# Column one-hots for the counting matmuls moved from VectorE to GpSimd, with the wait for finished cells moved to ScalarE

A Trainium2 kernel in raw Bass, reviewed for correctness before it was run.

## The reference

~~~python
import numpy as np
import jax
import jax.numpy as jnp
def _softmax(x, axis=-1):
    return jax.nn.softmax(x, axis=axis)
def _gelu(x):
    return jax.nn.gelu(x, approximate=True)
def _silu(x):
    return jax.nn.silu(x)
def _sigmoid(x):
    return jax.nn.sigmoid(x)
def _layernorm(x, axis=-1, eps=1e-05):
    m = jnp.mean(x, axis=axis, keepdims=True)
    v = jnp.var(x, axis=axis, keepdims=True)
    return (x - m) / jnp.sqrt(v + eps)
def _scatter_add(tgt, idx, src, axis=0):
    return tgt.at[idx].add(src)
def _segment_sum(src, seg, n):
    return jax.ops.segment_sum(src, seg, n)
kernel_name = 'mk_gps_d1_gnn_r8_e2f42a'
def setup_inputs(seed: int=0):
    np.random.seed(seed)
    _w = jnp.asarray
    def _rec_inputs():
        import jax
        import jax.numpy as jnp
        _gk = jax.random.key(seed)
        x = -0.0003713 + 1 * jax.random.normal(jax.random.fold_in(_gk, 1), (6250, 256), jnp.float32)
        src = jax.random.randint(jax.random.fold_in(_gk, 2), (200000,), 0, 6250, jnp.int32)
        dst = jnp.minimum((6250 * jax.random.uniform(jax.random.fold_in(_gk, 3), (200000,)) ** 2.0).astype(jnp.int32), 49999)
        _o = jnp.argsort(dst, stable=True)
        src = src[_o]
        dst = dst[_o]
        return (x, src, dst)
    x, src, dst = _rec_inputs()
    def _L0_gnn_setup():
        import jax, jax.numpy as jnp
        import numpy as np
        N = 6250
        E = 200000
        D = 256
        H = 256
        EPS = 1e-05
        def _gnn_layer(x, row, col, W, b, g, beta):
            n = x.shape[0]
            neigh = x[col]
            agg = jax.ops.segment_sum(neigh, row, num_segments=n)
            deg = jax.ops.segment_sum(jnp.ones((row.shape[0],), x.dtype), row, num_segments=n)
            deg = jnp.maximum(deg, 1.0)[:, None]
            h = (x + agg / deg) @ W.T + b
            mu = jnp.mean(h, axis=-1, keepdims=True)
            var = jnp.mean(jnp.square(h - mu), axis=-1, keepdims=True)
            hn = (h - mu) * jax.lax.rsqrt(var + EPS) * g + beta
            return jax.nn.silu(hn)
        key = jax.random.key(seed)
        ks = jax.random.split(key, 12)
        x = jax.random.normal(ks[0], (N, D), dtype=jnp.float32)
        edge_index = jax.random.randint(ks[1], (2, E), 0, N, dtype=jnp.int32)
        s0 = 1.0 / np.sqrt(D)
        s1 = 1.0 / np.sqrt(H)
        W0 = jax.random.uniform(ks[2], (H, D), jnp.float32, -s0, s0)
        b0 = jax.random.uniform(ks[3], (H,), jnp.float32, -s0, s0)
        g0 = jnp.ones((H,), jnp.float32)
        beta0 = jnp.zeros((H,), jnp.float32)
        W1 = jax.random.uniform(ks[4], (H, H), jnp.float32, -s1, s1)
        b1 = jax.random.uniform(ks[5], (H,), jnp.float32, -s1, s1)
        g1 = jnp.ones((H,), jnp.float32)
        beta1 = jnp.zeros((H,), jnp.float32)
        return {'x': x, 'edge_index': edge_index, 'W0': W0, 'b0': b0, 'g0': g0, 'beta0': beta0, 'W1': W1, 'b1': b1, 'g1': g1, 'beta1': beta1}
    _L0_gnn_all = _L0_gnn_setup()
    _L0_gnn_in = {k: v for k, v in _L0_gnn_all.items() if k in ('W0', 'b0', 'g0', 'beta0', 'W1', 'b1', 'g1', 'beta1')}
    del _L0_gnn_all
    def _L0_mix_setup():
        import jax, jax.numpy as jnp
        import numpy as np
        HEADS, DIM_HEAD = (8, 64)
        EPS = 1e-05
        def instance_norm(t):
            mu = jnp.mean(t, axis=-1, keepdims=True)
            var = jnp.mean((t - mu) ** 2, axis=-1, keepdims=True)
            return (t - mu) * jax.lax.rsqrt(var + EPS)
        key = jax.random.key(seed)
        k1, k2, k3, k4 = jax.random.split(key, 4)
        B, N, D = (8, 1024, 256)
        inner = HEADS * DIM_HEAD
        x = jax.random.normal(k1, (B, N, D), jnp.float32)
        w_qkv = jax.random.normal(k2, (3 * inner, D), jnp.float32) / np.sqrt(D).astype(np.float32)
        w_out = jax.random.normal(k3, (D, inner), jnp.float32) / np.sqrt(inner).astype(np.float32)
        b_out = 0.01 * jax.random.normal(k4, (D,), jnp.float32)
        return {'x': x, 'w_qkv': w_qkv, 'w_out': w_out, 'b_out': b_out}
    _L0_mix_all = _L0_mix_setup()
    _L0_mix_in = {k: v for k, v in _L0_mix_all.items() if k in ('w_qkv', 'w_out', 'b_out')}
    del _L0_mix_all
    def _L0_ffn_setup():
        import math
        import jax, jax.numpy as jnp
        import numpy as np
        CAPACITY_FACTOR = 1.25
        TOP_K = 2
        LN_EPS = 1e-05
        def _layer_norm(x, gamma, beta):
            mu = jnp.mean(x, axis=-1, keepdims=True)
            var = jnp.var(x, axis=-1, keepdims=True)
            return (x - mu) * jax.lax.rsqrt(var + LN_EPS) * gamma + beta
        key = jax.random.key(seed)
        ks = jax.random.split(key, 4)
        B, S, D, F, E = (8, 512, 256, 512, 8)
        x = jax.random.normal(ks[0], (B, S, D), dtype=jnp.float32)
        Wr = jax.random.normal(ks[1], (D, E), dtype=jnp.float32) / np.sqrt(D)
        br = jnp.zeros((E,), jnp.float32)
        W1 = jax.random.normal(ks[2], (E, D, F), dtype=jnp.float32) / np.sqrt(D)
        b1 = jnp.zeros((E, F), jnp.float32)
        W2 = jax.random.normal(ks[3], (E, F, D), dtype=jnp.float32) / np.sqrt(F)
        b2 = jnp.zeros((E, D), jnp.float32)
        gamma = jnp.ones((D,), jnp.float32)
        beta = jnp.zeros((D,), jnp.float32)
        return {'x': x, 'Wr': Wr, 'br': br, 'W1': W1, 'b1': b1, 'W2': W2, 'b2': b2, 'gamma': gamma, 'beta': beta}
    _L0_ffn_all = _L0_ffn_setup()
    _L0_ffn_in = {k: v for k, v in _L0_ffn_all.items() if k in ('Wr', 'br', 'W1', 'b1', 'W2', 'b2', 'gamma', 'beta')}
    del _L0_ffn_all
    return {'x': x, 'src': src, 'dst': dst, 'L0_gnn_W0': _L0_gnn_in['W0'], 'L0_gnn_b0': _L0_gnn_in['b0'], 'L0_gnn_g0': _L0_gnn_in['g0'], 'L0_gnn_beta0': _L0_gnn_in['beta0'], 'L0_gnn_W1': _L0_gnn_in['W1'], 'L0_gnn_b1': _L0_gnn_in['b1'], 'L0_gnn_g1': _L0_gnn_in['g1'], 'L0_gnn_beta1': _L0_gnn_in['beta1'], 'L0_mix_w_qkv': _L0_mix_in['w_qkv'], 'L0_mix_w_out': _L0_mix_in['w_out'], 'L0_mix_b_out': _L0_mix_in['b_out'], 'L0_ffn_Wr': _L0_ffn_in['Wr'], 'L0_ffn_br': _L0_ffn_in['br'], 'L0_ffn_W1': _L0_ffn_in['W1'], 'L0_ffn_b1': _L0_ffn_in['b1'], 'L0_ffn_W2': _L0_ffn_in['W2'], 'L0_ffn_b2': _L0_ffn_in['b2'], 'L0_ffn_gamma': _L0_ffn_in['gamma'], 'L0_ffn_beta': _L0_ffn_in['beta']}
def reference(x, src, dst, L0_gnn_W0, L0_gnn_b0, L0_gnn_g0, L0_gnn_beta0, L0_gnn_W1, L0_gnn_b1, L0_gnn_g1, L0_gnn_beta1, L0_mix_w_qkv, L0_mix_w_out, L0_mix_b_out, L0_ffn_Wr, L0_ffn_br, L0_ffn_W1, L0_ffn_b1, L0_ffn_W2, L0_ffn_b2, L0_ffn_gamma, L0_ffn_beta):
    import jax
    import jax.numpy as jnp
    def _L0_gnn_ref(x, edge_index, W0, b0, g0, beta0, W1, b1, g1, beta1):
        import jax, jax.numpy as jnp
        import numpy as np
        N = 6250
        E = 200000
        D = 256
        H = 256
        EPS = 1e-05
        def _gnn_layer(x, row, col, W, b, g, beta):
            n = x.shape[0]
            neigh = x[col]
            agg = jax.ops.segment_sum(neigh, row, num_segments=n)
            deg = jax.ops.segment_sum(jnp.ones((row.shape[0],), x.dtype), row, num_segments=n)
            deg = jnp.maximum(deg, 1.0)[:, None]
            h = (x + agg / deg) @ W.T + b
            mu = jnp.mean(h, axis=-1, keepdims=True)
            var = jnp.mean(jnp.square(h - mu), axis=-1, keepdims=True)
            hn = (h - mu) * jax.lax.rsqrt(var + EPS) * g + beta
            return jax.nn.silu(hn)
        row, col = (edge_index[0], edge_index[1])
        x = _gnn_layer(x, row, col, W0, b0, g0, beta0)
        x = _gnn_layer(x, row, col, W1, b1, g1, beta1)
        return x
    def _L0_mix_ref(x, w_qkv, w_out, b_out):
        import jax, jax.numpy as jnp
        import numpy as np
        HEADS, DIM_HEAD = (8, 64)
        EPS = 1e-05
        def instance_norm(t):
            mu = jnp.mean(t, axis=-1, keepdims=True)
            var = jnp.mean((t - mu) ** 2, axis=-1, keepdims=True)
            return (t - mu) * jax.lax.rsqrt(var + EPS)
        B, N, _ = x.shape
        H, Dh = (HEADS, DIM_HEAD)
        qkv = jnp.einsum('bnd,ed->bne', x, w_qkv)
        q, k, v = jnp.split(qkv, 3, axis=-1)
        def to_heads(t):
            return t.reshape(B, N, H, Dh).transpose(0, 2, 1, 3)
        q, k, v = (to_heads(q), to_heads(k), to_heads(v))
        k = instance_norm(k)
        v = instance_norm(v)
        dots = jnp.einsum('bhnd,bhne->bhde', k, v)
        out = jnp.einsum('bhnd,bhde->bhne', q, dots) / N
        out = out.transpose(0, 2, 1, 3).reshape(B, N, H * Dh)
        return jnp.einsum('bne,de->bnd', out, w_out) + b_out
    def _L0_ffn_ref(x, Wr, br, W1, b1, W2, b2, gamma, beta):
        import math
        import jax, jax.numpy as jnp
        import numpy as np
        CAPACITY_FACTOR = 1.25
        TOP_K = 2
        LN_EPS = 1e-05
        def _layer_norm(x, gamma, beta):
            mu = jnp.mean(x, axis=-1, keepdims=True)
            var = jnp.var(x, axis=-1, keepdims=True)
            return (x - mu) * jax.lax.rsqrt(var + LN_EPS) * gamma + beta
        B, S, D = x.shape
        E = Wr.shape[1]
        N = B * S
        K = TOP_K
        logits = jnp.mean(x, axis=1) @ Wr + br
        routing_weights = jax.nn.softmax(logits, axis=-1)
        capacity = float(math.ceil(N * CAPACITY_FACTOR / E))
        expected_loads = routing_weights.sum(axis=0) * (N / B)
        scale = jnp.where(expected_loads > capacity, capacity / expected_loads, 1.0)
        routing_weights = jax.nn.softmax(routing_weights * scale, axis=-1)
        rw_tok = jnp.broadcast_to(routing_weights[:, None, :], (B, S, E)).reshape(N, E)
        top_w, top_i = jax.lax.top_k(rw_tok, K)
        top_w = jax.nn.softmax(top_w, axis=-1)
        xf = x.reshape(N, D)
        h = jax.nn.gelu(jnp.einsum('nd,edf->enf', xf, W1) + b1[:, None, :], approximate=False)
        y = jnp.einsum('enf,efd->end', h, W2) + b2[:, None, :]
        w_dense = jnp.zeros((N, E), x.dtype).at[jnp.arange(N)[:, None], top_i].add(top_w)
        out = jnp.einsum('ne,end->nd', w_dense, y).reshape(B, S, D)
        out = _layer_norm(out + x, gamma, beta)
        return out
    edge_index = jnp.stack([src, dst])
    xn = _layernorm(x, axis=-1)
    x = x + _L0_gnn_ref(xn, edge_index, L0_gnn_W0, L0_gnn_b0, L0_gnn_g0, L0_gnn_beta0, L0_gnn_W1, L0_gnn_b1, L0_gnn_g1, L0_gnn_beta1) + _L0_mix_ref(xn[None], L0_mix_w_qkv, L0_mix_w_out, L0_mix_b_out)[0]
    x = x + _L0_ffn_ref(_layernorm(x, axis=-1)[None], L0_ffn_Wr, L0_ffn_br, L0_ffn_W1, L0_ffn_b1, L0_ffn_W2, L0_ffn_b2, L0_ffn_gamma, L0_ffn_beta)[0]
    return x
_drawn_inputs = setup_inputs
def setup_inputs(seed=0):
    import zlib
    import numpy as np
    out = dict(_drawn_inputs(seed))
    spreads = {'L0_gnn_g0': (1.0, 0.2),
     'L0_gnn_beta0': (0.0, 0.1),
     'L0_gnn_g1': (1.0, 0.2),
     'L0_gnn_beta1': (0.0, 0.1),
     'L0_ffn_br': (0.0, 0.1),
     'L0_ffn_b1': (0.0, 0.393),
     'L0_ffn_b2': (0.0, 0.271),
     'L0_ffn_gamma': (1.0, 0.2),
     'L0_ffn_beta': (0.0, 0.1)}
    factors = {'L0_mix_b_out': 7.99}
    for name, (base, spread) in spreads.items():
        noise = np.random.default_rng([zlib.crc32(name.encode()), seed]).standard_normal(out[name].shape)
        drawn = base * np.exp(spread * noise) if base else spread * noise
        out[name] = jnp.asarray(drawn.astype(out[name].dtype))
    for name, factor in factors.items():
        out[name] = (out[name] * factor).astype(out[name].dtype)
    return out
~~~

## The kernel before

This version passed the check below.

Parts that the change does not touch are left out, as marked.

~~~python
from contextlib import ExitStack
import concourse.bass as bass
from concourse import mybir
F32 = mybir.dt.float32
F16 = mybir.dt.float16
BF16 = mybir.dt.bfloat16
I32 = mybir.dt.int32
U16 = mybir.dt.uint16
ALU = mybir.AluOpType
ACT = mybir.ActivationFunctionType
AX = mybir.AxisListType
P = 128
N = 6250
E = 200000
D = 256
DC = D // P
NT = 50
LAST = N // P
RB = LAST + 1
EC = 1564
NP = NT // 2
XW = 2 * D + 2
HEADS, DH = 8, 64
PAIRS = HEADS // 2
INNER = HEADS * DH
NE, F = 8, 512
FJ = 2 * F // P
EPS = 1e-5
X_SCALE = 2048.0
CAP = float(-(-N * 5 // (4 * NE)))
LG_W = 11
W = 1 << LG_W
LG_P = 7
LG_I = LG_W + LG_P
MARK = 1 << 30
ROW_SH, COL_SH, CB_SH = 20, 13, 7
GR = 512
NRG = -(-RB * P // GR)
NCB = RB
G = NRG * NCB
CELL_SH, KC_SH = 16, 9
PAD_NODE = NRG * GR
PADKEY = MARK | (G + 1) << CELL_SH
CELLS = RB << ROW_SH
HEAVY = NT - 1
HALF = NT // 2
CH = W // P
NCH = -(-E // P)
CONSTS = 14 + 8
STEPS = -(-(NCH + G - 1) // 4) * 4
NG = STEPS // 4
PB = [0, 128, 512, 1024, 1536, 2048, STEPS]
CW = 7
NBK = 4
RSLOTS = 8
IOTA = 640
assert W * P >= P * EC and RB <= 49 and G + 1 < 1 << 10 and NCB % CW == 0 and G < IOTA
assert NP % 4 == 1 and NP > 9 and RB == NT - 1 and N <= NCB * P and PAD_NODE >= RB * P
ROUNDS = 2 * LG_P
ROW_WINDOWS, FIRST_TICK, WINDOW_TICKS = 12, 18, 4
WINDOWS = [2] * ROW_WINDOWS + [0, 3, 0, 3, 0, 3, 1, 3, 1, 3, 2, 3, 2, 2]
WSTART = [sum(WINDOWS[:w]) for w in range(len(WINDOWS) + 1)]
assert WSTART[-1] == NT and len(WINDOWS) == ROW_WINDOWS + ROUNDS
def window_of(t):
    return next(w for w in range(len(WINDOWS)) if t < WSTART[w + 1])
def loaded(nc, ap, engine, most):
    return nc.values_load_multi_w_load_instructions(
        ap, engines=(engine,), min_val=1, max_val=most,
# ... lines 69 to 71 left out
M_AT, HEAVY_AT, WMAX_AT, SCALES_AT = 2, 22, 48, 132
OUT_AT = {**{140 + 8 * i: i for i in range(10)}, **{260 + 8 * i: 10 + i for i in range(11)},
          **{388 + 8 * i: 21 + i for i in range(4)}}
TABLE_AT = {424 + 5 * i: i for i in range(NP)}
PIECE_AT = {PB[q] // 4 - 31: q for q in range(1, len(PB) - 1)}
assert len(OUT_AT) == len(TABLE_AT) == NP and max(TABLE_AT) + 2 < NG
SPILL_AT = {n + 9: p for n, p in OUT_AT.items()}
XIN_AT = {n + 13: p + 2 for n, p in OUT_AT.items() if p + 2 < NP}
WRITE_AT = {n + 2: p for n, p in TABLE_AT.items()}
WLOAD_AT = {HEAVY_AT + 18: 0, **{WMAX_AT + 10 * k + 2: k + 1 for k in range(4)}}
REST_AT = 200
class Chain:
    def __init__(self, eng, sem):
        self.eng, self.sem, self.n, self.at = eng, sem, 0, 0
    def link(self, ins):
        ins.then_inc(self.sem, 1)
        self.n += 1
        self.eng.wait_ge(self.sem, self.at + self.n)
        if not isinstance(self.at, int):
            self.eng.nop(nofuse=True)
# ... lines 92 to 114 left out
def gps_layer(nc, x, src, dst, w0, b0, g0, be0, w1, b1, g1, be1, wq, wkv, wo, bo,
              wr, br, fw1, fb1, fw2, fb2, ga, be, out):
    ctx = ExitStack()
    with ctx:
        def sb(name, shape, dt=F32):
            return ctx.enter_context(nc.sbuf_tensor(name, shape, dt))
        def sem(name):
            return ctx.enter_context(nc.semaphore(name))
        counts = nc.dram_tensor("counts", [CELLS, 1], F16, kind="Internal").ap()
        spill = nc.dram_tensor("residual", [NT * P, D], F32, kind="Internal").ap()
        table = [nc.dram_tensor(f"table{n}", [NT * P, 2 * D], F16, kind="Internal").ap() for n in range(2)]
        slabs = counts.rearrange("(r w) o -> r (w o)", w=1 << COL_SH)
        rest = nc.dram_tensor("remainders", [RB << 2 * CB_SH, 1], F16, kind="Internal").ap()
        rests = rest.rearrange("(r w) o -> r (w o)", w=P)
        outer = sb("outer", [P, NT * XW // 2])
        xn = sb("xn", [P, NT * D])
        tabs = sb("tabs", [P, NT * XW // 2])
        ringf = sb("ring", [P, NT * P])
        big = sb("big", [P, 4096])
        xT = [sb(f"xT{b}", [P, 2 * D]) for b in range(2)]
        val = sb("val", [P, 4 * D], F16)
        stats = sb("stats", [P, NT * 6])
        mv = sb("mv", [P, NT * 2])
# ... lines 138 to 153 left out
        heavy = sb("heavy", [P, 8])
        hval = sb("heavy_value", [P, 2], F16)
        fsc = sb("product_scales", [P, 16])
        zsc = sb("z_scales", [P, 2])
        xs, res = outer[:, 0:NT * D], tabs[:, 0:NT * D]
        xtab = [b[:, :].bitcast(F16).rearrange("p (t c) -> p t c", c=XW) for b in (tabs, outer)]
        mean_acc = val[:, :].bitcast(F32)[:, 0:2 * D]
        e_src, e_dst = xn[:, 0:EC].bitcast(I32), xn[:, EC:2 * EC].bitcast(I32)
        e_t1, e_t2 = xn[:, 2 * EC:3 * EC].bitcast(I32), xn[:, 3 * EC:4 * EC].bitcast(I32)
        sort = [ringf[:, 0:W], ringf[:, W:2 * W]]
        zero_t = ringf[:, 6144:6208].bitcast(F16)
        chunk1 = ringf[:, 6208:6224]
        shift = ringf[:, 6272:6400]
        sgn = small[:, 302:304]
        iota16 = val[:, 0:IOTA]
        ones16, minus64 = val[:, IOTA:IOTA + 1], val[0:1, 656:784]
        place = val[0:1, 784:792].bitcast(U16)
        iota_c = outer[:, 11520:12032].bitcast(F16).rearrange("p (c k) -> p c k", k=8)
        field_i = [None, ringf[:, 2 * W:3 * W].bitcast(I32), outer[:, 7616:9664].bitcast(I32)]
        fields = outer[:, 0:3456].bitcast(F16).rearrange("p (a k e) -> p a k e", a=3, e=P)
        diff = outer[:, 4352:7616].bitcast(F16).rearrange("p (a k e) -> p a k e", a=3, e=P)
        chunk_end = outer[:, 12032:12049]
        chunk_end_q = outer[:, 12052:12069]
        cell_of = outer[:, 12072:12088]
        past = outer[:, 0:4352].bitcast(F16).rearrange("p (k t) -> p k t", t=512)
        upto = ringf[:, 0:5120].bitcast(F16).rearrange("p (k g) -> p k g", g=IOTA)
        row_v = outer[:, 7616:8640].rearrange("p (b t) -> p b t", b=2)
        col_v = outer[:, 8640:9152].bitcast(F16).rearrange("p (b t) -> p b t", b=2)
        cell1 = outer[0:1, 9664:10176].bitcast(U16).rearrange("p (b t) -> p b t", b=2)
        ends = outer[0:1, 10176:10496].bitcast(U16)
        step_bank = outer[0:1, 12384:12640].bitcast(U16)
        words = outer[0:1, 12640:12704].bitcast(U16).rearrange("p (b t) -> p b t", b=2)
        xin = [outer[:, 10496 + n * 512:10496 + (n + 1) * 512] for n in range(2)]
        hot_c = ringf[:, 0:1024].bitcast(F16).rearrange("p (b c k) -> p b c k", b=2, k=8)
        hot_r = [ringf[:, 1024 + n * 256:1280 + n * 256].bitcast(F16) for n in range(6)]
        hot_r += [outer[:, 9152 + n * 256:9408 + n * 256].bitcast(F16) for n in range(2)]
        held = ringf[:, 2560:6144].bitcast(F16).rearrange("p (b q c r) -> p b q c r", b=2, q=GR // P, r=P)
        hkeys = tabs[:, 0:W]
        h_a, h_b = tabs[:, 2048:4096], tabs[:, 4096:6144]
        eq = tabs[:, 6144:6144 + W // 2 + 1].bitcast(F16)
        quarter = tabs[:, 7200:7200 + W // 2].bitcast(F16)
        last = tabs[:, 8224:8224 + W // 2].bitcast(F16)
        vh = tabs[:, 9248:9248 + W // 2].bitcast(F16)
        r_first, r_eq = tabs[0:1, 10272:10400], tabs[0:1, 10400:10529]
        r_len, r_full, r_end = tabs[0:1, 10529:10657], tabs[0:1, 10657:10785], tabs[0:1, 10785:10914]
        carry = small[:, 300:301]
        hk = heavy[:, 0:1]
        h_cell, h_node, h_tmp, h_part = (heavy[:, n:n + 1].bitcast(I32) for n in (1, 2, 3, 4))
        h_f = small[:, 286:298]
        h_step = small[:, 272:284]
        wkv_s = tabs[:, 2048:4096]
        wq_s = tabs[:, 4096:5120]
        wo_s = tabs[:, 5120:6144]
        kv = [tabs[:, 6144 + n * 1024:6144 + (n + 1) * 1024] for n in range(4)]
        kv_sq = [tabs[:, 0:1024], tabs[:, 1024:2048], ringf[:, 4096:5120], ringf[:, 5120:6144]]
        kv_of = kv[0]
        m_s = tabs[:, 10240:11264]
        dots_s = tabs[:, 11264:11776]
        zeros = tabs[:, 11776:12288]
        fw_all = tabs[:, 2048:6144]
        g_s = big[:, 0:512]
        gw = [big[:, 512:1024], big[:, 1024:1536]]
        gvec = [(big[:, 1536:1792], big[:, 1792:2048]), (big[:, 2048:2304], big[:, 2304:2560])]
        fw1_in, fw2_in = ringf[:, 0:2048], ringf[:, 2048:4096]
        w1p = big[:, 0:2048].bitcast(F16).rearrange("p (h c) -> p h c", h=2)
        w2p = big[:, 2048:4096].bitcast(F16).rearrange("p (h c) -> p h c", h=2)
        xfp = xtab[1]
        hid = [ringf[:, 4096 + n * 512:4096 + (n + 1) * 512] for n in range(2)]
        hp = ringf[:, 0:2048].bitcast(F16).rearrange("p (s h c) -> p s h c", s=4, h=2)
        gab, beb = fvec[:, 0:D], fvec[:, D:2 * D]
        brow = [big[:, 2560:2816], big[:, 2816:3072]]
        b2two = xT[0][:, :]
        gwp = [w.bitcast(F16).rearrange("p (h c) -> p h c", h=2) for w in gw]
        bparts = [brow[l].bitcast(BF16) for l in range(2)]
        borow, b2row = big[0:1, 3072:3328], b2two[:, 0:D]
        stage = [big[:, 3328:3840], big[:, 0:512]]
        xTs = [t[:, :].bitcast(F16).rearrange("p (h c) -> p h c", h=2) for t in xT]
        slab = [ringf[:, n * 1600:(n + 1) * 1600].bitcast(F16).rearrange("p (c r) -> p c r", r=P) for n in range(4)]
        iota_b = small[:, 50:100]
        mean_all, var_all = mv[:, 0:NT], mv[:, NT:2 * NT]
        mean_s, mean_row = ringf[:, 0:D], ringf[0:1, D:2 * D]
        ps = ctx.enter_context(nc.psum_tensor("banks", [P, 4096], F32))
        bank = [ps[:, n * 512:(n + 1) * 512] for n in range(8)]
        def stats_of(n, b, q):
            k = n // 2 * 48 + b * 24
# ... lines 239 to 257 left out
        def both(ap):
            return ap.unsqueeze(1).to_broadcast([P, 2, D])
        def tile(buf, t, n=1):
            return buf[:, bass.ds(t * D, n * D)]
        s_edges, s_w, s_wmix = sem("edges_in"), sem("weights_in"), sem("mix_weights_in")
        s_x = sem("x_in")
        s_const = sem("constants")
        s_pre = sem("pool_steps")
        s_zt, s_zeroed, s_junk, s_padk = sem("zero_tile"), sem("remainders_cleared"), sem("quarters"), sem("pad_keys")
        s_rows, s_turned, s_evict = sem("rows_sorted"), sem("keys_transposed"), sem("keys_copied_by_act")
        s_run, s_runt = sem("run_facts"), sem("run_facts_transposed")
        s_heavy, s_hcell = sem("heavy_cells"), sem("heavy_cells_written")
        s_dec, s_conv = sem("key_fields"), sem("key_fields_as_f16")
        s_first, s_firstp, s_diff = sem("first_steps"), sem("first_steps_shifted"), sem("field_differences")
        s_past, s_piece, s_ready = sem("chunks_past"), sem("piece_product"), sem("piece_ready")
        s_upto, s_uptop, s_ends = sem("cells_reached"), sem("cell_ends_product"), sem("cell_ends")
        s_hot, s_step, s_free = sem("one_hots"), sem("steps_done"), sem("cell_banks_free")
        s_gate, s_done = sem("groups_open"), sem("cells_done")
        s_cell, s_held = sem("cells_copied"), [sem("cells_stored0"), sem("cells_stored1")]
        s_xin, s_spill = [sem("x_pair_in0"), sem("x_pair_in1")], [sem("residual_out0"), sem("residual_out1")]
        s_dve = sem("dve_chain")
        block = ctx.enter_context(nc.Block())
        s_sc = sem("table_scales")
        s_sq1, s_rs1, s_nmr, s_nrm = sem("ln1_var"), sem("ln1_std"), sem("ln1_scale"), sem("ln1_done")
        s_hi = sem("table1_high")
        s_lo = [sem("table0_low"), sem("table1_low")]
        s_tab = [sem("table0_written"), sem("table1_written")]
        s_hrow = [sem("heavy_rows0"), sem("heavy_rows1")]
        s_wc = sem("kv_weights_centred")
        s_mtp, s_mxT, s_kvp, s_kvc, s_kvq, s_kvr, s_kvs, s_kn, s_dots = (
            sem("mix_transposed"), sem("mix_xT"), sem("kv_product"), sem("kv_copied"), sem("kv_squares"),
            sem("kv_var"), sem("kv_std"), sem("k_scaled"), sem("dots_added"))
        s_dd, s_mp, s_mc, s_gp, s_gc = (sem("dots_diag"), sem("m_product"), sem("m_copied"),
# ... lines 291 to 320 left out
        FN_GROUPS = LAST // 4
# ... lines 322 to 331 left out
        def _(sp):
# ... lines 333 to 341 left out
            for l, (w, g, b, r) in enumerate(((w0, g0, be0, b0), (w1, g1, be1, b1))):
                sp.dma_start(gw[l].rearrange("p (c e) -> p c e", c=DC), w.rearrange("(c p) e -> p c e", p=P)).then_inc(s_w, 16)
                sp.dma_start(gvec[l][0], g.to_broadcast([P, D])).then_inc(s_w, 16)
                sp.dma_start(gvec[l][1], b.to_broadcast([P, D])).then_inc(s_w, 16)
                sp.dma_start(brow[l], r.to_broadcast([P, D])).then_inc(s_w, 16)
            sp.dma_start(borow, bo).then_inc(s_w, 16)
            sp.dma_start(wr_s[:, :].rearrange("p (c e) -> p c e", c=DC), wr.rearrange("(c p) e -> p c e", p=P)).then_inc(s_w, 16)
            sp.dma_start(br_s[:, :], br).then_inc(s_w, 16)
            sp.wait_ge(s_zt, 1)
            sp.dma_start(rests.rearrange("(b p) c -> p b c", p=P), zero_t.unsqueeze(1).to_broadcast([P, RB, P])).then_inc(s_zeroed, 16)
            def x_pair(p):
                sp.dma_start(two(xin[p % 2]), x[p * 2 * P:(p + 1) * 2 * P, :].rearrange("(t p) d -> p t d", p=P)).then_inc(s_xin[p % 2], 16)
            sp.wait_ge(s_conv, 3)
            x_pair(0)
            x_pair(1)
            sp.dma_start(gab, ga.to_broadcast([P, D])).then_inc(s_fvec, 16)
            sp.dma_start(beb, be.to_broadcast([P, D])).then_inc(s_fvec, 16)
            def weights_in(n):
                if n == 0:
# ... lines 361 to 377 left out
            def write_table(l, p):
                sp.wait_ge(s_lo[l], p + 1)
                sp.dma_start(table[l][bass.ds(p * 2 * P, 2 * P), :].rearrange("(t p) c -> p t c", p=P),
                             xtab[l][:, bass.ds(p * 2, 2), 0:2 * D]).then_inc(s_tab[l], 16)
            q = -1
            for n in range(NG):
# ... lines 384 to 393 left out
                if n * 4 == PB[q + 1]:
                    q += 1
                    sp.wait_ge(s_ready, q + 1)
                u = n * 4 + 3 - PB[q]
                cell, = loaded(nc, cell1[:, q % 2, u:u + 1], mybir.EngineType.SP, G + 1)
# ... lines 399 to 420 left out
            sp.wait_ge(s_hcell, 16)
            sp.wait_ge(s_step, STEPS)
            for p in range(3):
                load_slabs(0, p)
# ... lines 425 to 438 left out
            for k, v in enumerate(chosen):
                sp.dma_start(fw1_in[:, k * 1024:(k + 1) * 1024].rearrange("p (c f) -> p c f", c=DC),
                             fw1[bass.ds(v, 1), :, :].rearrange("o (c p) f -> p (o c) f", p=P)).then_inc(s_fw1, 16)
                sp.dma_start(small[:, 80 + 4 * k:84 + 4 * k], fb1[bass.ds(v, 1), :, :].rearrange("o p c -> p (o c)")).then_inc(s_fw1, 16)
            for k, v in enumerate(chosen):
                sp.dma_start(fw2_in[:, k * 1024:(k + 1) * 1024].rearrange("p (c f) -> p c f", c=F // P),
                             fw2[bass.ds(v, 1), :, :].rearrange("o (c p) f -> p (o c) f", p=P)).then_inc(s_fw2, 16)
                sp.dma_start(b2two[:, k * D:(k + 1) * D], fb2[bass.ds(v, 1), :].to_broadcast([P, D])).then_inc(s_fw2, 16)
            with sp.Fori(0, FN_GROUPS) as g:
                sp.wait_ge(s_out, g + 1)
                sp.dma_start(out[bass.ds(g * 4 * P, 4 * P), :].rearrange("(t p) d -> p t d", p=P),
                             tile(xn, g * 4, 4).rearrange("p (t d) -> p t d", d=D)).then_inc(s_fdma, 16)
            sp.wait_ge(s_out, FN_GROUPS + 1)
# ... lines 452 to 454 left out
        def _(pool):
# ... lines 456 to 469 left out
            pool.affine_select(out=valid[:, :], in_=valid[:, :], compare_op=ALU.is_ge, fill=0.0, base=N - LAST * P - 1,
                               pattern=[[0, 1]], channel_multiplier=-1).then_inc(s_const, 1)
            pool.affine_select(out=shift, in_=shift, compare_op=ALU.not_equal, fill=1.0, base=1,
                               pattern=[[-1, P]], channel_multiplier=1).then_inc(s_const, 1)
            pool.iota(sgn[:, 0:1].bitcast(I32), [[0, 1]], base=0, channel_multiplier=1).then_inc(s_const, 1)
            pool.memset(eps_c[:, :], EPS).then_inc(s_const, 1)
            pool.iota(iota16, [[1, IOTA]], base=0, channel_multiplier=0, allow_small_or_imprecise_dtypes=True).then_inc(s_const, 1)
            pool.memset(ones16, 1.0).then_inc(s_const, 1)
            pool.memset(minus64, -64.0).then_inc(s_const, 1)
            for n in range(8):
                pool.memset(place[:, n:n + 1], 4 ** n).then_inc(s_const, 1)
            pool.iota(chunk1, [[1, CH]], base=1, channel_multiplier=CH, allow_small_or_imprecise_dtypes=True).then_inc(s_const, 1)
            pool.wait_ge(s_dots, NT + 1)
            pool.memset(quarter, 0.25).then_inc(s_junk, 1)
            pool.wait_ge(s_zeroed, 16)
            pool.wait_ge(s_ends, 1)
            for g in range(G):
                if g == REST_AT:
                    pool.wait_ge(s_heavy, 1)
                    pool.indirect_dma_start(rest, bass.IndirectOffsetOnAxis(ap=h_cell, axis=0), hval[:, 0:1], None).then_inc(s_hcell, 16)
                end, = loaded(nc, ends[:, g:g + 1], mybir.EngineType.Pool, STEPS)
                pool.wait_ge(s_step, end)
                pool.sem_inc(s_done, 1)
            def affine(l, p):
                pool.wait_ge(s_nr[l], p + 1)
                pool.nop(nofuse=True)
                pool.tensor_tensor(two(tile(xn, p * 2, 2)), two(tile(xn, p * 2, 2)), both(gvec[l][1]),
                                   op=ALU.add).then_inc(s_gb[l], 1)
            def heavy_rows(l):
                pool.wait_ge(s_tab[l], NP * 16)
                pool.indirect_dma_start(xtab[l][:, HEAVY, 0:2 * D], None, table[l],
                                        bass.IndirectOffsetOnAxis(ap=h_node, axis=0)).then_inc(s_hrow[l], 16)
            heavy_rows(0)
            with pool.Fori(0, NP) as p:
                affine(0, p)
            heavy_rows(1)
            def sum_rows(p):
                pool.wait_ge(s_xf, p + 1)
                pool.nop(nofuse=True)
                if isinstance(p, int) and p == 0:
                    pool.tensor_copy(mean_acc, tile(xn, 0, 2)).then_inc(s_macc, 1)
                else:
# ... lines 512 to 531 left out
        def _(act):
            act.wait_ge(s_const, CONSTS)
            def norm(t):
                act.activation(tile(xn, t), tile(xs, t), ACT.Identity, bias=nmr[:, t:t + 1], scale=rstd[:, t:t + 1]).then_inc(s_nrm, 1)
            def mix_xT(t):
                act.wait_ge(s_mtp, t + 1)
                if t >= 2:
                    act.wait_ge(s_kvp, t - 1)
                act.activation(xT[t % 2][:, 0:D], bank[6][:, 0:D], ACT.Copy).then_inc(s_mxT, 1)
            def kv_copies(t):
                act.wait_ge(s_kvp, t + 1)
# ... lines 543 to 580 left out
            for n in range(ROUNDS):
                to = sort[1 - home[n]]
                act.wait_ge(s_turned, 2 * n + 1)
                if n % 2 == 0:
                    (turned, plain), (turned_ps, plain_ps) = flipped(to[:, 0:1024], n // 2), flipped(ps[:, 0:1024], n // 2)
                    act.activation(turned, turned_ps, ACT.Copy, scale=-1.0)
                    for o, i in zip(plain, plain_ps):
                        ins = act.activation(o, i, ACT.Copy)
                else:
                    ins = act.activation(to[:, 0:1024], ps[:, 0:1024], ACT.Copy)
                ins.then_inc(s_evict, 1)
                w = ROW_WINDOWS + n
                window(w)
                if n < ROUNDS - 1:
                    kv_stds(w)
            assert normed == NT
            act.wait_ge(s_nrm, NT)
            act.activation(iota_c, iota16[:, 0:P].unsqueeze(2).to_broadcast([P, P, 8]), ACT.Copy, scale=0.5).then_inc(s_conv, 1)
            for n, (a, scale) in enumerate(((0, 1.0), (2, 64.0), (1, 0.5))):
                act.wait_ge(s_dec, n + 1)
                act.activation(fields[:, a, 1:CH + 1, :], (sort[1 - home[ROUNDS]].bitcast(I32) if a == 0 else field_i[a]).rearrange("p (k e) -> p k e", e=P),
                               ACT.Copy, scale=scale).then_inc(s_conv, 1)
            kv_stds(ROW_WINDOWS + ROUNDS - 1)
            act.activation(hkeys, sort[home[ROUNDS]], ACT.Copy).then_inc(s_conv, 1)
            for g in range(G):
                b, c = g // CW % 2, g % CW
                act.wait_ge(s_done, g + 1)
                if c == 0 and g >= 2 * CW:
                    act.wait_ge(s_held[b], g // (2 * CW) * 16)
                cell_bank = bank[(g + 1) % NBK]
                act.activation(held[:, b, :, c, :], cell_bank.rearrange("p (q r) -> p q r", r=P), ACT.Copy, scale=0.25).then_inc(s_cell, 1)
                act.activation(cell_bank, cell_bank, ACT.Copy, scale=0.0).then_inc(s_free, 1)
                if c == CW - 1:
                    rg, cb = g // NCB, g % NCB - c
                    q = min(GR // P, RB - rg * (GR // P))
                    act.wait_ge(s_cell, g + 1)
                    act.dma_start(slabs[rg * GR:rg * GR + q * P, cb * P:(cb + CW) * P].rearrange("(q p) c -> p q c", p=P),
                                  held[:, b, 0:q, :, :].rearrange("p q c r -> p q (c r)")).then_inc(s_held[b], 16)
            def table_high(l, p):
                act.activation(xtab[l][:, bass.ds(p * 2, 2), 0:D], two(tile(xn, p * 2, 2)), ACT.Copy,
                               scale=scale_c[:, l:l + 1]).then_inc(s_hi, 1)
            def zT(l, p, b):
                act.wait_ge(s_zt_[l], p + 1)
# ... lines 624 to 627 left out
                act.nop(nofuse=True)
                act.activation(xTs[b][:, 0, :], bank[4 + b], ACT.Copy, scale=zsc[:, l:l + 1]).then_inc(s_zc[l], 1)
            def h_rows(l, p, b):
                act.wait_ge(s_h[l], p + 1)
                act.nop(nofuse=True)
                act.activation(tile(xn, p * 2, 2), bank[6 + b], ACT.Copy, scale=fsc[:, 12 + l:13 + l]).then_inc(s_hc[l], 1)
            def deviations(n, p, b):
                act.wait_ge(s_var[n], p + 1)
# ... lines 636 to 641 left out
            def xfT(p):
                act.wait_ge(s_ft, p + 1)
                act.activation(xfp[:, p * 2:p * 2 + 2, 0:D], two(bank[p % 4]), ACT.Copy, scale=X_SCALE).then_inc(s_fc, 1)
            for n in range(2):
                act.wait_ge(s_spill[n], sum(p % 2 == n for p in range(NP)) * 16)
# ... lines 647 to 676 left out
            for k in range(2):
                act.activation(w1p[:, 0, k * 1024:(k + 1) * 1024], fw1_in[:, k * 1024:(k + 1) * 1024], ACT.Copy,
                               scale=fsc[:, 0:1]).then_inc(s_w1h, 1)
            for k in range(2):
                act.wait_ge(s_w2t, k + 1)
                act.activation(w2p[:, 0, k * 1024:(k + 1) * 1024], fw2_in[:, k * 1024:(k + 1) * 1024], ACT.Copy).then_inc(s_w2h, 1)
            act.activation(small[:, 316:317], small[:, 317:318], ACT.Gelu)
            def gelus(g, nt, before):
                w = nt * P
                for j in range(FJ):
# ... lines 687 to 691 left out
                    act.activation(hid[j % 2][:, 0:w], bank[4 + j % 4][:, 0:w], ACT.Gelu,
                                   bias=small[:, 80 + j:81 + j], scale=fsc[:, 10:11]).then_inc(s_gelu, 1)
                    act.wait_ge(s_gelu, n + 1)
                    if j == 3 and (not isinstance(g, int) or g > 0):
# ... lines 696 to 698 left out
                    act.nop(nofuse=True)
                    act.activation(hp[:, j % 4, 0, 0:w], hid[j % 2][:, 0:w], ACT.Copy, scale=fsc[:, 2:3]).then_inc(s_hhi, 1)
                    if j == 4 and before:
                        std(g - 1)
# ... lines 703 to 712 left out
        def _(pe):
            mm = pe.matmul
            PARTS = ((0, 0), (0, 1), (1, 0))
# ... lines 716 to 789 left out
            m.then_inc(s_uptop, 1)
            pe.wait_ge(s_ends, 1)
            zeros16 = zeros.bitcast(F16)
            for n in range(NBK):
# ... lines 794 to 816 left out
            def run_turn(n):
                pe.wait_ge(s_run, n + 1)
                if n == 0:
                    pe.wait_ge(s_conv, 5)
                    pe.transpose(bank[7][0:1, 0:P], hkeys[:, 0:1], ident[:, :])
                    m = pe.transpose(bank[7][0:1, P:2 * P], hkeys[:, W - 1:W], ident[:, :])
# ... lines 823 to 844 left out
            def out_product(p):
# ... lines 846 to 851 left out
                m.then_inc(s_op, 1)
            def banks_of_steps(at):
                if at.shape[-1] == 2:
                    at = at.bitcast(I32)
                return nc.values_load_multi_w_load_instructions(
                    at, engines=(mybir.EngineType.PE,), skip_runtime_bounds_check_because="used under masks of two bits alone")[1][0]
            q = -1
            for n in range(NG):
                t0 = n * 4
                if t0 == PB[q + 1]:
                    q += 1
                    pe.wait_ge(s_ready, q + 1)
                if t0 % 16 == 0:
                    u = (t0 - PB[q]) // 8
                    word = banks_of_steps(words[:, q % 2, u:u + min(16, STEPS - t0) // 8])
                pe.wait_ge(s_gate, n + 1)
                pe.wait_ge(s_hot, n + 1)
                for t in range(t0, t0 + 4):
                    k, j = divmod(t % 16, 5)
                    if j == 0 and k:
                        word = word >> 10
                    at = (word & (NBK - 1 << 2 * j)) * (512 >> 2 * j)
                    mm(ps[:, bass.ds(at, 512)], hot_c[:, t // 8 % 2, :, t % 8], hot_r[t % RSLOTS],
                       start=False, stop=False, skip_group_check=True).then_inc(s_step, 1)
                for first_n, piece in PIECE_AT.items():
                    if 0 <= n - first_n - 1 <= CH:
                        if n == first_n + 1:
                            pe.wait_ge(s_ready, piece)
                            pe.wait_ge(s_oa, sum(o < n for o in OUT_AT))
                        piece_part(piece, n - first_n - 1)
                if n in (M_AT, M_AT + 4):
                    m_products((n - M_AT) // 4)
                if n == M_AT + 8:
                    g_products()
                if n in (HEAVY_AT + 1, HEAVY_AT + 5, HEAVY_AT + 9, HEAVY_AT + 13):
                    run_turn((n - HEAVY_AT) // 4)
                if n == SCALES_AT - 1:
                    weight_scales()
# ... lines 890 to 1056 left out
        def _(dve):
# ... lines 1058 to 1102 left out
            def centre_kv():
# ... lines 1104 to 1106 left out
                link(dve.tensor_scalar(small[:, 0:32], small[:, 0:32], -1.0 / DH, None, op0=ALU.mult))
                dve.tensor_tensor(wg, wg, small[:, 0:32].unsqueeze(2).to_broadcast([P, 32, DH]), op=ALU.add).then_inc(s_wc, 1)
                dve.memset(zeros, 0.0).then_inc(s_wc, 1)
                link(dve.memset(dots_s, 0.0))
            def kv_norms(w):
# ... lines 1112 to 1126 left out
                for t in range(WSTART[w], WSTART[w + 1]):
                    k = b + 96 + (t - WSTART[w]) * 8
                    dve.wait_ge(s_kvc, t + 1)
                    kg = kv[t % 4][:, 0:512].rearrange("p (g e) -> p g e", e=DH)
                    dve.tensor_tensor(kg, kg, msc[:, k:k + 8].unsqueeze(2).to_broadcast([P, 8, DH]), op=ALU.mult).then_inc(s_kn, 1)
            def beside_rows(tick):
                if tick == FIRST_TICK - 3:
# ... lines 1134 to 1199 left out
            for n, a in enumerate((0, 2, 1)):
                dve.wait_ge(s_conv, n + 2)
                if a < 2:
                    ins = dve.tensor_tensor(diff[:, a, :, :], fields[:, a, 1:CH + 2, :], fields[:, a, 0:CH + 1, :], op=ALU.subtract)
# ... lines 1204 to 1210 left out
            def chunks_past(q, j):
# ... lines 1212 to 1215 left out
                of = chunk_end_q if q else chunk_end
                dve.tensor_scalar(past[:, j, 0:n], iota16[:, 0:n], of[:, j:j + 1], None, op0=ALU.is_ge).then_inc(s_past, 1)
            def piece_rows(q):
                n = PB[q + 1] - PB[q]
# ... lines 1220 to 1228 left out
                with nc.allow_low_precision(reason="whole numbers below 2 ** 16"):
                    dve.tensor_reduce(words[:, q % 2, 0:n // 8], eights, axis=AX.X, op=ALU.add).then_inc(s_ready, 1)
                dve.wait_ge(s_ready, q + 1)
            dve.wait_ge(s_conv, 5)
            for j in range(CH + 1):
                chunks_past(0, j)
# ... lines 1235 to 1240 left out
            dve.scalar_tensor_tensor(ends[:, 512:G], iota16[0:1, 512:G], 1.0, bank[2][0:1, 0:G - 512],
                                     op0=ALU.add, op1=ALU.add).then_inc(s_ends, 1)
            def dots_diagonal():
                dve.wait_ge(s_dots, NT + 1)
# ... lines 1245 to 1257 left out
            def runs(n):
                if n == 0:
                    dve.wait_ge(s_gc, 1)
                    dve.memset(r_eq, 0.0)
                    dve.memset(r_end, 0.0)
                    dve.tensor_tensor(eq[:, 1:W], hkeys[:, 1:W], hkeys[:, 0:W - 1], op=ALU.is_equal).then_inc(s_run, 1)
                    return
                dve.wait_ge(s_runt, n)
                if n == 1:
                    link(dve.tensor_copy(r_first, bank[7][0:1, 0:P]))
                    dve.tensor_tensor(r_eq[:, 1:P], r_first[:, 1:P], bank[7][0:1, P:2 * P - 1], op=ALU.is_equal).then_inc(s_run, 1)
                elif n == 2:
                    dve.tensor_copy(eq[:, 0:1], bank[7][:, 256:257])
# ... lines 1271 to 1383 left out
            def beside_steps(n):
# ... lines 1385 to 1393 left out
                if n == M_AT + 11:
                    g_copy()
                if n >= HEAVY_AT and (n - HEAVY_AT) % 4 == 0 and n <= HEAVY_AT + 16:
                    runs((n - HEAVY_AT) // 4)
                if n >= WMAX_AT and (n - WMAX_AT) % 10 == 0 and n < WMAX_AT + 40:
                    weights_max((n - WMAX_AT) // 10)
                if n == SCALES_AT:
                    weight_scales()
                if n - 3 in OUT_AT:
                    mixed_xT(OUT_AT[n - 3])
                if n - 7 in OUT_AT:
                    mixed(OUT_AT[n - 7])
                if n in TABLE_AT:
                    table0(TABLE_AT[n])
            q = 0
            for t in range(STEPS):
                if t % 4 == 0:
                    if t == PB[q + 1]:
                        q += 1
                    beside_steps(t // 4)
                u = t - PB[q]
                if t % 8 == 0:
                    if t >= 16:
                        dve.wait_ge(s_step, t - 8)
                    dve.tensor_tensor(hot_c[:, t // 8 % 2, :, :], iota_c,
                                      col_v[:, q % 2, u:u + 8].unsqueeze(1).to_broadcast([P, P, 8]), op=ALU.is_equal)
                if t % 4 == 0 and t >= RSLOTS:
                    dve.wait_ge(s_step, t - RSLOTS + 4)
                ins = dve.tensor_scalar(hot_r[t % RSLOTS], iota16[:, 0:GR], row_v[:, q % 2, u:u + 1], None, op0=ALU.is_equal)
                if t % 4 == 3:
                    ins.then_inc(s_hot, 1)
            def table_low(l, p):
                dve.wait_ge(s_hi, p + 1)
                dve.nop(nofuse=True)
                dve.scalar_tensor_tensor(xtab[l][:, bass.ds(p * 2, 2), D:2 * D], two(tile(xn, p * 2, 2)), scale_c[:, l:l + 1],
                                         xtab[l][:, bass.ds(p * 2, 2), 0:D], op0=ALU.mult, op1=ALU.subtract).then_inc(s_lo[l], 1)
            for n in range(2):
                dve.wait_ge(s_spill[n], sum(p % 2 == n for p in range(NP)) * 16)
            dve.wait_ge(s_step, STEPS)
            dve.wait_ge(s_cell, G)
            dve.memset(xtab[1][:, :, 2 * D:XW], 1.0)
            def z_tile(l, p, b, q):
# ... lines 1436 to 1442 left out
                agg = bank[(b if l == 0 else 1 - b) * 2 + q]
                u = small[:, bass.ds(t, 1)]
                if l == 0:
                    link(dve.tensor_scalar(uinv[:, bass.ds(t, 1)], agg[:, D:D + 1], 0.25, None, op0=ALU.max))
                    link(dve.reciprocal(uinv[:, bass.ds(t, 1)], uinv[:, bass.ds(t, 1)]))
                    link(dve.tensor_scalar(u, uinv[:, bass.ds(t, 1)], unscale_c[:, 0:1], None, op0=ALU.mult))
                dve.scalar_tensor_tensor(stage[b][:, q * D:(q + 1) * D], agg[:, 0:D], u, tile(xn, t),
                                         op0=ALU.mult, op1=ALU.add).then_inc(s_z[l], 1)
# ... lines 1451 to 1638 left out
def kernel(**inputs):
# ... lines 1640 to 1664 left out
    args = {n: nc.dram_tensor(f"in_{n}", v.shape, mybir.dt.from_np(v.dtype), kind="ExternalInput").ap() for n, v in arrays.items()}
    out = nc.dram_tensor("out", (NT * P, D), F32, kind="ExternalOutput").ap()
# ... lines 1667 to 1670 left out
~~~

## The change

The step loop builds a column one-hot and a row one-hot per step and multiplies them into count cells in PSUM. This version takes the column one-hots off VectorE. GpSimd writes one 128-wide slot per step into a ring of sixteen, comparing a plain `iota_c` with a per-partition float32 scalar from `col_v`, and signals PE through `s_hotc` every four steps. ScalarE now reads the cell ends itself and waits on `s_step`, which replaces the relay through GpSimd and `s_done`.

~~~diff
--- before.py
+++ after.py
@@ -167,9 +167,9 @@
         sgn = small[:, 302:304]
         iota16 = val[:, 0:IOTA]
         ones16, minus64 = val[:, IOTA:IOTA + 1], val[0:1, 656:784]
         place = val[0:1, 784:792].bitcast(U16)
-        iota_c = outer[:, 11520:12032].bitcast(F16).rearrange("p (c k) -> p c k", k=8)
+        iota_c = outer[:, 11520:11584].bitcast(F16)
         field_i = [None, ringf[:, 2 * W:3 * W].bitcast(I32), outer[:, 7616:9664].bitcast(I32)]
         fields = outer[:, 0:3456].bitcast(F16).rearrange("p (a k e) -> p a k e", a=3, e=P)
         diff = outer[:, 4352:7616].bitcast(F16).rearrange("p (a k e) -> p a k e", a=3, e=P)
         chunk_end = outer[:, 12032:12049]
@@ -177,17 +177,17 @@
         cell_of = outer[:, 12072:12088]
         past = outer[:, 0:4352].bitcast(F16).rearrange("p (k t) -> p k t", t=512)
         upto = ringf[:, 0:5120].bitcast(F16).rearrange("p (k g) -> p k g", g=IOTA)
         row_v = outer[:, 7616:8640].rearrange("p (b t) -> p b t", b=2)
-        col_v = outer[:, 8640:9152].bitcast(F16).rearrange("p (b t) -> p b t", b=2)
+        col_v = outer[:, 8640:9664].rearrange("p (b t) -> p b t", b=2)
         cell1 = outer[0:1, 9664:10176].bitcast(U16).rearrange("p (b t) -> p b t", b=2)
         ends = outer[0:1, 10176:10496].bitcast(U16)
         step_bank = outer[0:1, 12384:12640].bitcast(U16)
         words = outer[0:1, 12640:12704].bitcast(U16).rearrange("p (b t) -> p b t", b=2)
         xin = [outer[:, 10496 + n * 512:10496 + (n + 1) * 512] for n in range(2)]
-        hot_c = ringf[:, 0:1024].bitcast(F16).rearrange("p (b c k) -> p b c k", b=2, k=8)
+        hot_c = ringf[:, 0:1024].bitcast(F16).rearrange("p (s c) -> p s c", c=P)
         hot_r = [ringf[:, 1024 + n * 256:1280 + n * 256].bitcast(F16) for n in range(6)]
-        hot_r += [outer[:, 9152 + n * 256:9408 + n * 256].bitcast(F16) for n in range(2)]
+        hot_r += [big[:, 3328 + n * 256:3584 + n * 256].bitcast(F16) for n in range(2)]
         held = ringf[:, 2560:6144].bitcast(F16).rearrange("p (b q c r) -> p b q c r", b=2, q=GR // P, r=P)
         hkeys = tabs[:, 0:W]
         h_a, h_b = tabs[:, 2048:4096], tabs[:, 4096:6144]
         eq = tabs[:, 6144:6144 + W // 2 + 1].bitcast(F16)
@@ -271,9 +271,9 @@
         s_first, s_firstp, s_diff = sem("first_steps"), sem("first_steps_shifted"), sem("field_differences")
         s_past, s_piece, s_ready = sem("chunks_past"), sem("piece_product"), sem("piece_ready")
         s_upto, s_uptop, s_ends = sem("cells_reached"), sem("cell_ends_product"), sem("cell_ends")
         s_hot, s_step, s_free = sem("one_hots"), sem("steps_done"), sem("cell_banks_free")
-        s_gate, s_done = sem("groups_open"), sem("cells_done")
+        s_gate, s_hotc = sem("groups_open"), sem("column_one_hots")
         s_cell, s_held = sem("cells_copied"), [sem("cells_stored0"), sem("cells_stored1")]
         s_xin, s_spill = [sem("x_pair_in0"), sem("x_pair_in1")], [sem("residual_out0"), sem("residual_out1")]
         s_dve = sem("dve_chain")
         block = ctx.enter_context(nc.Block())
@@ -481,16 +481,23 @@
             pool.iota(chunk1, [[1, CH]], base=1, channel_multiplier=CH, allow_small_or_imprecise_dtypes=True).then_inc(s_const, 1)
             pool.wait_ge(s_dots, NT + 1)
             pool.memset(quarter, 0.25).then_inc(s_junk, 1)
             pool.wait_ge(s_zeroed, 16)
-            pool.wait_ge(s_ends, 1)
-            for g in range(G):
-                if g == REST_AT:
+            pool.wait_ge(s_conv, 2)
+            q = -1
+            for t in range(STEPS):
+                if t == PB[q + 1]:
+                    q += 1
+                    pool.wait_ge(s_ready, q + 1)
+                if t == (HEAVY_AT + 20) * 4:
                     pool.wait_ge(s_heavy, 1)
                     pool.indirect_dma_start(rest, bass.IndirectOffsetOnAxis(ap=h_cell, axis=0), hval[:, 0:1], None).then_inc(s_hcell, 16)
-                end, = loaded(nc, ends[:, g:g + 1], mybir.EngineType.Pool, STEPS)
-                pool.wait_ge(s_step, end)
-                pool.sem_inc(s_done, 1)
+                u = t - PB[q]
+                if t % 4 == 0 and t >= 16:
+                    pool.wait_ge(s_step, t - 12)
+                ins = pool.tensor_scalar(hot_c[:, t % 16, :], iota_c, col_v[:, q % 2, u:u + 1], None, op0=ALU.is_equal)
+                if t % 4 == 3:
+                    ins.then_inc(s_hotc, 1)
             def affine(l, p):
                 pool.wait_ge(s_nr[l], p + 1)
                 pool.nop(nofuse=True)
                 pool.tensor_tensor(two(tile(xn, p * 2, 2)), two(tile(xn, p * 2, 2)), both(gvec[l][1]),
@@ -594,18 +601,20 @@
                 if n < ROUNDS - 1:
                     kv_stds(w)
             assert normed == NT
             act.wait_ge(s_nrm, NT)
-            act.activation(iota_c, iota16[:, 0:P].unsqueeze(2).to_broadcast([P, P, 8]), ACT.Copy, scale=0.5).then_inc(s_conv, 1)
+            act.activation(iota_c, iota16[:, 0:P], ACT.Copy, scale=0.5).then_inc(s_conv, 1)
             for n, (a, scale) in enumerate(((0, 1.0), (2, 64.0), (1, 0.5))):
                 act.wait_ge(s_dec, n + 1)
                 act.activation(fields[:, a, 1:CH + 1, :], (sort[1 - home[ROUNDS]].bitcast(I32) if a == 0 else field_i[a]).rearrange("p (k e) -> p k e", e=P),
                                ACT.Copy, scale=scale).then_inc(s_conv, 1)
             kv_stds(ROW_WINDOWS + ROUNDS - 1)
             act.activation(hkeys, sort[home[ROUNDS]], ACT.Copy).then_inc(s_conv, 1)
+            act.wait_ge(s_ends, 1)
             for g in range(G):
+                end, = loaded(nc, ends[:, g:g + 1], mybir.EngineType.Activation, STEPS)
                 b, c = g // CW % 2, g % CW
-                act.wait_ge(s_done, g + 1)
+                act.wait_ge(s_step, end)
                 if c == 0 and g >= 2 * CW:
                     act.wait_ge(s_held[b], g // (2 * CW) * 16)
                 cell_bank = bank[(g + 1) % NBK]
                 act.activation(held[:, b, :, c, :], cell_bank.rearrange("p (q r) -> p q r", r=P), ACT.Copy, scale=0.25).then_inc(s_cell, 1)
@@ -864,15 +873,16 @@
                 if t0 % 16 == 0:
                     u = (t0 - PB[q]) // 8
                     word = banks_of_steps(words[:, q % 2, u:u + min(16, STEPS - t0) // 8])
                 pe.wait_ge(s_gate, n + 1)
+                pe.wait_ge(s_hotc, n + 1)
                 pe.wait_ge(s_hot, n + 1)
                 for t in range(t0, t0 + 4):
                     k, j = divmod(t % 16, 5)
                     if j == 0 and k:
                         word = word >> 10
                     at = (word & (NBK - 1 << 2 * j)) * (512 >> 2 * j)
-                    mm(ps[:, bass.ds(at, 512)], hot_c[:, t // 8 % 2, :, t % 8], hot_r[t % RSLOTS],
+                    mm(ps[:, bass.ds(at, 512)], hot_c[:, t % 16, :], hot_r[t % RSLOTS],
                        start=False, stop=False, skip_group_check=True).then_inc(s_step, 1)
                 for first_n, piece in PIECE_AT.items():
                     if 0 <= n - first_n - 1 <= CH:
                         if n == first_n + 1:
@@ -1411,13 +1421,8 @@
                     if t == PB[q + 1]:
                         q += 1
                     beside_steps(t // 4)
                 u = t - PB[q]
-                if t % 8 == 0:
-                    if t >= 16:
-                        dve.wait_ge(s_step, t - 8)
-                    dve.tensor_tensor(hot_c[:, t // 8 % 2, :, :], iota_c,
-                                      col_v[:, q % 2, u:u + 8].unsqueeze(1).to_broadcast([P, P, 8]), op=ALU.is_equal)
                 if t % 4 == 0 and t >= RSLOTS:
                     dve.wait_ge(s_step, t - RSLOTS + 4)
                 ins = dve.tensor_scalar(hot_r[t % RSLOTS], iota16[:, 0:GR], row_v[:, q % 2, u:u + 1], None, op0=ALU.is_equal)
                 if t % 4 == 3:
~~~

## The check

The check is the build for the chip, then a run in the instruction-level simulator with its race detector on. The run must end, and the outputs must be finite and agree with the reference within bounds. The ways it can end:

A. it passes
B. a data race: two accesses to the same memory (SBUF, PSUM or DRAM) that nothing orders, a PSUM bank conflict among them
C. a semaphore race: a wait that different increments can meet, or an increment or clear that is not ordered with a wait and can change what the wait sees
D. deadlock or hang: instructions wait on each other for ever, whether the build finds the cycle, the simulator stops, or the run times out
E. NaN or inf turns up in an output or on the way
F. wrong values: finite, but they differ from the reference by more than the check allows
G. a read of memory that was never written or still holds another tile's data, or an access out of bounds
H. the build refuses the kernel: no space, an operand or instruction that the hardware rules do not allow, or a check of the builder such as low-precision accumulation
I. the chip stops the program with an error

## The review, before the run

**Ring reuse of `hot_c`: safe.** The ring has sixteen slots. At each group start with `t >= 16`, Pool waits `s_step >= t - 12`. Slots t..t+3 last held steps t-16..t-13, and that count means those steps are finished. PE waits `s_hotc >= n + 1`. Pool makes 550 increments (STEPS = 2200) and PE makes 550 waits.

**`hot_r`: ring order safe.** The wait `t - RSLOTS + 4` is unchanged. Slots 6 and 7 move to `big[:, 3328:3840]`, which is `stage[0]`. VectorE writes `stage` only after `dve.wait_ge(s_step, STEPS)`. The start-up loads into `big` end at column 3328.

**`col_v`: safe.** It is now float32 over `outer[:, 8640:9664]`, inside `field_i[2]`. ScalarE's read of that field is covered by VectorE's `s_conv` 5 wait. When VectorE rewrites half `q % 2`, its waits on `s_step` reach Pool's older reads through PE and `s_hotc`. Index u stays below 512.

**`iota_c`: safe.** It has 128 F16 values in 64 words, clear of `xin` and `chunk_end`. Halves up to 63.5 are exact in F16 and float32, so equality holds.

**`ends` and cell eviction: order safe.** ScalarE waits `s_ends` before its loads, and each eviction follows `s_step >= end`. The later overwrite of `outer` waits `s_cell >= G`. One form is unusual: other register-valued waits on ScalarE, VectorE and GpSimd are followed by `nop(nofuse=True)`, but this one goes straight into an activation. That is a small build risk.

**Deadlock: none found.** Pool waits for `s_heavy` at t = 168, group 42. VectorE's last `runs` call is at group 38, and neither it nor PE needs Pool's group 42 to get there. `s_dots` at NT + 1 must be reached before the steps begin. The kv pipeline suggests it is, but the line is not shown.

**First writes of `hot_c`: least trusted.** `hot_c` is `ringf[:, 0:1024]`. `upto` is `ringf[:, 0:5120]`, with each row 320 words wide, so slots 0..15 lie over `upto` rows 0 to 3. VectorE writes `upto`, and PE reads it for the product that signals `s_uptop`.

Before the change, VectorE wrote `hot_c` after its code for `ends`, which consumes that PE product. Program order on VectorE therefore protected the region.

Now Pool writes it, and `pool.wait_ge(s_ends, 1)` has been removed. For t = 0..15 Pool has no `s_step` wait. What remains is `s_dots`, `s_zeroed`, `s_conv >= 2` and `s_ready >= 1`.

- `s_conv` comes from ScalarE, before `upto` is filled.
- `s_zeroed` is an unrelated DMA.
- `s_ready` = 1 is raised by the `words` reduction in `piece_rows(0)`, which depends on the piece product.

On PE, `m.then_inc(s_uptop, 1)` stands directly before `pe.wait_ge(s_ends, 1)`, so the first piece product appears to come before the `upto` product. On VectorE the call `piece_rows(0)` is hidden, but the visible order puts it before the last `ends` operation, most naturally before the `s_uptop` wait.

Then `s_ready` says nothing about PE's reads of `upto`. Pool may overwrite rows 0 to 3 while PE is still entitled to read them. Even if typical timing keeps them apart, no semaphore path orders the accesses. PE's later wait on `s_hotc` orders only the use of the one-hots, not the earlier reads of `upto`.

Two hidden arrangements would rescue it: `piece_rows(0)` after the `s_uptop` wait, or the last `s_dots` increment after the `upto` product on PE. Restoring Pool's wait on `s_ends` or adding one on `s_uptop` would close the gap.

Chances: A 24%, B 51%, C 3%, D 6%, E 1%, F 5%, G 2%, H 7%, I 1%.

Forecast: B

## The result

The version failed with a data race.

~~~text
RaceCondition: Single-core race (core 0)
WRITE(ring) without proper synchronization with prior op READ(ring) which is PE instruction #796, but this WRITE is only synchronized with PE instructions through #795.
Prior Instruction I-12592 :  PE Matmult wait:S[keys_copied_by_act]>=14 out=[dt.float32@banks_set+512:[[4096, 1], [1, 512]]] in=[dt.float16@ring_set:[[12800, 128], [1, 512]], dt.float16@val_set+640:[[1024, 128], [1, 1]]] start_tensor_calc=True stop_tensor_calc=False tile_size=(128, 32) tile_position=(0, 0) 
Current Instruction I-3315 :  PL TensorScalarPtr wait:S[piece_ready]>=1 out=[dt.float16@ring_set:[[12800, 128], [1, 128]]] in=[dt.float16@outer_set+23040:[[25700, 128], [1, 128]], dt.float32@outer_set+8640:[[12850, 128], [1, 1]]] op0=AluOpType.is_equal reverse0=False op1=AluOpType.bypass reverse1=False apply_transpose=False is_tensor_scalar_addr=False is_scalar_tensor_tensor=False is_tensor_tensor_scan=False negate_second_output=False 
~~~

## The repair

A later version passed the same check. Against the failing version:

~~~diff
--- before.py
+++ after.py
@@ -477,18 +477,19 @@
             pool.memset(ones16, 1.0).then_inc(s_const, 1)
             pool.memset(minus64, -64.0).then_inc(s_const, 1)
             for n in range(8):
                 pool.memset(place[:, n:n + 1], 4 ** n).then_inc(s_const, 1)
             pool.iota(chunk1, [[1, CH]], base=1, channel_multiplier=CH, allow_small_or_imprecise_dtypes=True).then_inc(s_const, 1)
             pool.wait_ge(s_dots, NT + 1)
             pool.memset(quarter, 0.25).then_inc(s_junk, 1)
             pool.wait_ge(s_zeroed, 16)
             pool.wait_ge(s_conv, 2)
+            pool.wait_ge(s_ends, 1)
             q = -1
             for t in range(STEPS):
                 if t == PB[q + 1]:
                     q += 1
                     pool.wait_ge(s_ready, q + 1)
                 if t == (HEAVY_AT + 20) * 4:
                     pool.wait_ge(s_heavy, 1)
                     pool.indirect_dma_start(rest, bass.IndirectOffsetOnAxis(ap=h_cell, axis=0), hval[:, 0:1], None).then_inc(s_hcell, 16)
                 u = t - PB[q]
~~~

## Why

The fault is a handover of `ringf` columns 0 to 1024 between engines, with one wait lost on the way.

`upto` is `ringf[:, 0:5120]` seen as float16 rows of 640. `hot_c` is `ringf[:, 0:1024]`, which is 2048 float16 elements or sixteen slots of 128. The slots therefore cover rows 0, 1 and 2 of `upto` and the first 128 elements of row 3.

In the tool message the prior operation is a PE matmul that reads 512 elements from the start of `ring`, against `val_set+640`, which is `ones16`, into `banks_set+512`, which is bank 1. That is the part of the `upto` product for row 0 and the first 512 cells.

The current operation is a Pool comparison that writes 128 elements at the start of `ring`, so slot 0. Its wait is `S[piece_ready]>=1`, and its scalar is at `outer_set+8640`, the first element of `col_v`. With `PB[0]` = 0 that wait belongs to the trip t = 0 (q = 0, u = 0).

Before the change VectorE wrote `hot_c`, after the code that finishes `ends`. That code consumes the `upto` product, so program order on VectorE protected the region. Pool kept `pool.wait_ge(s_ends, 1)`, because it loaded the ends.

The change gave Pool the writes and moved the loads to ScalarE. The wait went with them, as `act.wait_ge(s_ends, 1)`. What the lines shown still make Pool wait for before t = 0 is `s_dots`, `s_zeroed`, `s_conv` at 2 and `s_ready` at 1.

The checker says these reach PE only through instruction #795, and the product's matmul is #796. So the value 1 on `s_ready` says nothing about the product that follows. For t = 0 to 15 there is no `s_step` wait to help, and PE's new wait on `s_hotc` orders only later reads.

The repair is one line, `pool.wait_ge(s_ends, 1)` before the step loop. `s_ends` is raised by the VectorE instruction that writes `ends[:, 512:G]` and reads bank 2. `m.then_inc(s_uptop, 1)` stands on PE at the end of the product.

VectorE's wait on `s_uptop` is in lines left out. The passing run supports the chain from product to `s_uptop` to VectorE to `s_ends` to Pool. This is a real ordering, not a silencing of the check. One wait before the loop covers all sixteen first writes, because Pool issues them after it and later reuse is held by `pool.wait_ge(s_step, t - 12)`.

The rest of the change is untouched by the repair and passes: the sixteen-slot ring, float32 `col_v`, the moved `hot_r` slots and ScalarE's waits on `s_step`.

The evidence does not settle where VectorE fills `upto` relative to its `s_ready` increment. If it fills it afterwards, Pool's writes also conflicted with VectorE's. The report names one conflict only, and the repair's wait would cover both. Nor does it show whether the simulated values were wrong, since only the race is reported.

## On a chip

Yes, it could do harm: Pool may replace elements of `upto` before PE reads them, so the cell ends can come out wrong and ScalarE can evict cells at wrong steps. This rests on the code and on the Trainium skill's architecture overview, which says that engines run in parallel and unsynchronised access to the same memory is a real hazard. How often the timing would expose it is not run.

## The review in hindsight

The review named the right letter and the right place. The deciding step was to lay the new writer's buffer over its earlier use, "slots 0..15 lie over `upto` rows 0 to 3", and then to list what Pool still waited for once `pool.wait_ge(s_ends, 1)` was gone.

It also explained why the earlier version was safe: "Program order on VectorE therefore protected the region." That is the protection a move to another engine loses.

The review had to infer that `piece_rows(0)` comes before the wait on `s_uptop`, since those lines are left out. It marked this as the natural order and listed the arrangements that would have rescued the code. The tool message confirms the inference: the wait on `piece_ready` reaches PE only up to the instruction before the product. The fix it proposed, restoring Pool's wait on `s_ends`, is the repair that passed.

The small suspicion about a register-valued wait on ScalarE without a `nop` came to nothing. The repaired version keeps that form and passes.

## What to carry to other kernels

When a write moves from one engine to another, find every earlier use of those bytes under any name, and ask which of those uses was ordered before the write only through the old engine, by its own earlier waits and its program order. Each needs something that orders it before the new writer's write, such as a semaphore path or an explicit drain, above all on the first lap of a ring, before the reuse waits begin. A wait that seems to serve only code that is moving away, as `s_ends` served the loads here, may also be what the new writer needs.
